# A change to a kernel

A Trainium2 kernel in raw Bass. Each change is traced through the code before it is run; then its result is given, and at the end why.

## The inputs

The reference program's inputs, by name, type and shape:

~~~text
r_bottom_output: float32 [512, 128]
ids: int32 [512, 26]
tbl_0: float32 [125000, 128]
tbl_1: float32 [1000, 128]
tbl_2: float32 [1000, 128]
tbl_3: float32 [12500, 128]
tbl_4: float32 [1000, 128]
tbl_5: float32 [1000, 128]
tbl_6: float32 [12500, 128]
tbl_7: float32 [1250, 128]
tbl_8: float32 [12500, 128]
tbl_9: float32 [12500, 128]
tbl_10: float32 [12500, 128]
tbl_11: float32 [1000, 128]
tbl_12: float32 [1250, 128]
tbl_13: float32 [1000, 128]
tbl_14: float32 [1000, 128]
tbl_15: float32 [12500, 128]
tbl_16: float32 [1000, 128]
tbl_17: float32 [12500, 128]
tbl_18: float32 [1250, 128]
tbl_19: float32 [12500, 128]
tbl_20: float32 [12500, 128]
tbl_21: float32 [1250, 128]
tbl_22: float32 [1000, 128]
tbl_23: float32 [1000, 128]
tbl_24: float32 [1000, 128]
tbl_25: float32 [1000, 128]
W_top1: float32 [479, 512]
b_top1: float32 [512]
W_top2: float32 [512, 256]
b_top2: float32 [256]
W_top3: float32 [256, 1]
~~~

## The kernel

This version passes the check below.

~~~python
import concourse.bass as bass
from concourse import mybir
from contextlib import ExitStack
BATCH, DIM, TABLES = 512, 128, 26
FEATURES = TABLES + 1
SLOTS = 32
TILE = 128
TILES = BATCH // TILE
HID1, HID2 = 512, 256
TURN = 4
STRIPS = 4
STRIP_ITEMS = TILE // STRIPS
BANDS = (FEATURES - 1) // 2
FIRSTS_PER_CHUNK = 9
CHUNKS = FEATURES // FIRSTS_PER_CHUNK
CHUNK_ROWS = FIRSTS_PER_CHUNK * BANDS
BIAS_ROW = CHUNK_ROWS
SMALL = [1, 2, 4, 5, 11, 13, 14, 16, 22, 23, 24, 25]
BIG = [7, 12]
BIG_COUPLE = 2
PICKED = SMALL[:2 * BIG_COUPLE] + BIG + SMALL[2 * BIG_COUPLE:]
PICKS = len(PICKED)
COUPLES = PICKS // 2
GATHERED = [f for f in range(TABLES) if f not in PICKED]
ORDER = PICKED + GATHERED
SMALL_ROWS, BIG_ROWS = 1000, 1250
RPP, BIG_RPP = -(-SMALL_ROWS // 128), -(-BIG_ROWS // 128)
RAWS = 3
WARM_UP = 14
HALF = RPP // 2
FIRST_G = 1 + PICKS
TURNS = [list(range(i, min(i + TURN, FEATURES))) for i in range(FIRST_G, FEATURES, TURN)]
NT = len(TURNS)
def rpp(i):
    return BIG_RPP if i // 2 == BIG_COUPLE else RPP
def places(i):
    half = rpp(i) // 2
    return list(range(half, rpp(i))) + list(range(1, half)) + [0]
def dve_onehots(j):
    return sum((2 if k == 0 else 1) * (rpp(2 * k) - 1) for k in range(j))
def act_onehots(j):
    return sum(2 if k == 0 else 1 for k in range(j))
AFTER_PICK = {2: [(0, 0)], 3: [(0, 1)], 4: [(0, 2)], 6: [(1, 0)], 7: [(1, 1)], 8: [(1, 2)], 10: [(2, 0)], 11: [(2, 1)],
              13: [(2, 2)]}
TAIL_TURNS = [(3, 0), ("z", 0), (3, 1), ("z", 1), (3, 2), ("z", 2), ("z", 3)]
TURN_ORDER = [rows for i in range(PICKS) for rows in AFTER_PICK.get(i, [])] + TAIL_TURNS
PLACE = {what: n for n, what in enumerate(TURN_ORDER)}
BY_ACT = [n < len(TURN_ORDER) - len(TAIL_TURNS) for n in range(len(TURN_ORDER))]
COPIES = [BY_ACT[:n + 1].count(BY_ACT[n]) for n in range(len(TURN_ORDER))]
def dlrm_tower(nc, bottom_turned, ids, picked_ids, picked, tables, w1, w2, b2, w3, out):
    f32, f32r, i32 = mybir.dt.float32, mybir.dt.float32r, mybir.dt.int32
    ALU, ACT = mybir.AluOpType, mybir.ActivationFunctionType
    with ExitStack() as ctx:
        def sb(name, shape, dt=f32):
            return ctx.enter_context(nc.sbuf_tensor(name, shape, dt))
        def ps(name, shape):
            return ctx.enter_context(nc.psum_tensor(name, shape, f32))
        def sem(name):
            return ctx.enter_context(nc.semaphore(name))
        ids_all = sb("ids_all", [128, TILES, TABLES], i32)
        ids_wide = [sb(f"ids_wide{i}", [128, 2, BATCH], i32) for i in range(2)]
        row_int = sb("row_int", [128, RPP + BIG_RPP], i32)
        row_of = sb("row_of", [128, RPP + BIG_RPP])
        minus_row = sb("minus_row", [128, RPP + BIG_RPP])
        distance = sb("distance", [128, 2, BATCH])
        table_raw = [sb(f"table_raw{i}", [128, BIG_RPP, DIM]) for i in range(RAWS)]
        table_hi = [sb(f"table_hi{i}", [128, BIG_RPP, DIM], f32r) for i in range(2)]
        table_lo = [sb(f"table_lo{i}", [128, BIG_RPP, DIM], f32r) for i in range(2)]
        onehot = [sb(f"onehot{i}", [128, RPP, 2, BATCH], f32r) for i in range(2)]
        bottom_t = sb("bottom_t", [128, BATCH])
        rows = [sb(f"rows{i}", [128, FEATURES - FIRST_G, DIM]) for i in range(2)]
        features = sb("features", [128, BATCH // 2, FEATURES, 2])
        grams = sb("grams", [128, FEATURES - 1 + BANDS, SLOTS])
        bands = [sb(f"bands{i}", [128, CHUNKS, CHUNK_ROWS]) for i in range(2)]
        pairs = [sb(f"pairs{i}", [128, CHUNKS, TILE]) for i in range(2)]
        ident = sb("ident", [128, 128])
        with nc.sbuf_tensor("onehot_far", [128, BIG_RPP - RPP, 2, BATCH], f32r) as onehot_far:
            pass
        w1_sb = sb("w1_sb", [128, CHUNKS + 1, HID1])
        w2_sb = sb("w2_sb", [128, HID1 // 128, HID2])
        b2_sb = sb("b2_sb", [128, HID2 // 128])
        w3_sb = sb("w3_sb", [128, HID2 // 128])
        h1 = sb("h1", [128, HID1 // 128, TILE])
        h2 = sb("h2", [128, HID2 // 128, TILE])
        y_sb = distance[0:1, 0, :]
        turn_ps = [ps(f"turn_ps{i}", [128, TURN, TILE]) for i in range(2)]
        prod_ps = [ps(f"prod_ps{i}", [128, STRIP_ITEMS, SLOTS]) for i in range(2)]
        mlp_ps = [ps(f"mlp_ps{i}", [128, 4, TILE]) for i in range(2)]
        pick_ps = mlp_ps
        def first_row(i):
            return RPP if rpp(i) > RPP else 0
        def onehot_of(i, c):
            if c < RPP:
                return onehot[i // 2 % 2][:, c, :, :]
            return onehot_far[:, c - RPP, :, :]
        ids_in = sem("ids_in")
        first_wide_in = sem("first_wide_in")
        wide_in = [sem(f"wide_in{i}") for i in range(2)]
        first_half_in = sem("first_half_in")
        first_hi_ready = sem("first_hi_ready")
        first_lo_ready = sem("first_lo_ready")
        table_in = [sem(f"table_in{i}") for i in range(RAWS)]
        bottom_in = sem("bottom_in")
        w1_in = sem("w1_in")
        mlp_in = sem("mlp_in")
        rows_in = [[sem(f"rows_in{i}_{g}") for g in range(NT)] for i in range(2)]
        ident_zero = sem("ident_zero")
        ident_ready = sem("ident_ready")
        row_int_ready = sem("row_int_ready")
        row_of_ready = sem("row_of_ready")
        minus_row_ready = sem("minus_row_ready")
        distance_ready = sem("distance_ready")
        onehot_act = sem("onehot_act")
        hi_ready = sem("hi_ready")
        lo_ready = sem("lo_ready")
        onehot_ready = sem("onehot_ready")
        picked_done = sem("picked_done")
        picks_ready = sem("picks_ready")
        fills_ready = sem("fills_ready")
        warm_ready = sem("warm_ready")
        bottom_ready = sem("bottom_ready")
        turned = sem("turned")
        turn_dve = sem("turn_dve")
        turn_act = sem("turn_act")
        prods_done = sem("prods_done")
        grams_ready = sem("grams_ready")
        bands_ready = sem("bands_ready")
        h1_done = sem("h1_done")
        h1_ready = sem("h1_ready")
        h2_done = sem("h2_done")
        h2_ready = sem("h2_ready")
        y_done = sem("y_done")
        y_ready = sem("y_ready")
        out_done = sem("out_done")
        block = ctx.enter_context(nc.Block())
        @block.sync
        def _(sp):
            sp.dma_start(ids_all[:], ids).then_inc(ids_in, 16)
            sp.dma_start(table_raw[0][:, HALF:RPP, :], picked[0][:, HALF:RPP, :]).then_inc(first_half_in, 16)
            sp.dma_start(table_raw[0][:, 0:HALF, :], picked[0][:, 0:HALF, :]).then_inc(table_in[0], 16)
            sp.dma_start(ids_wide[0][:, 1, :], picked_ids[0][1].partition_broadcast(128)).then_inc(wide_in[0], 16)
            for i in range(1, PICKS):
                if i % 2 == 1 and i + 1 < PICKS:
                    j = (i + 1) // 2
                    if j >= 2:
                        sp.wait_ge(onehot_ready, dve_onehots(j - 1))
                        sp.wait_ge(distance_ready, act_onehots(j - 1))
                    sp.dma_start(ids_wide[j % 2][:], picked_ids[j].partition_broadcast(128)).then_inc(wide_in[j % 2], 16)
                if i >= RAWS:
                    sp.wait_ge(lo_ready, i - RAWS + 1)
                    sp.wait_ge(hi_ready, i - RAWS + 1)
                sp.dma_start(table_raw[i % RAWS][:, 0:rpp(i), :], picked[i]).then_inc(table_in[i % RAWS], 16)
                if i == 2:
                    sp.dma_start(bottom_t[:], bottom_turned).then_inc(bottom_in, 16)
            sp.wait_ge(picked_done, 2 * BIG_COUPLE + 2)
            for c in range(CHUNKS + 1):
                sp.dma_start(w1_sb[:, c, :], w1[128 * c:128 * c + 128, :]).then_inc(w1_in, 16)
            sp.dma_start(w2_sb[:], w2.rearrange("(c p) n -> p c n", p=128)).then_inc(mlp_in, 16)
            sp.dma_start(b2_sb[:], b2).then_inc(mlp_in, 16)
            sp.dma_start(w3_sb[:], w3).then_inc(mlp_in, 16)
            sp.wait_ge(y_ready, TILES)
            sp.dma_start(out.rearrange("b n -> n b"), y_sb).then_inc(out_done, 16)
            sp.wait_ge(out_done, 16)
        @block.gpsimd
        def _(pool):
            nc.gpsimd.iota(row_int[:, 0:RPP], pattern=[[1, RPP]], base=0, channel_multiplier=RPP
                           ).then_inc(row_int_ready, 1)
            nc.gpsimd.iota(row_int[:, RPP:], pattern=[[1, BIG_RPP]], base=0, channel_multiplier=BIG_RPP
                           ).then_inc(row_int_ready, 1)
            nc.gpsimd.memset(ident[:], 0.0).then_inc(ident_zero, 1)
            pool.wait_ge(ident_zero, 1)
            nc.gpsimd.affine_select(out=ident[:], in_=ident[:], compare_op=ALU.not_equal, fill=1.0, base=0,
                                    pattern=[[-1, 128]], channel_multiplier=1).then_inc(ident_ready, 1)
            pool.wait_ge(ids_in, 16)
            for t in range(TILES):
                for g, turn in enumerate(TURNS):
                    if t >= 2:
                        pool.wait_ge(turned, PLACE[(t - 2, g)] + 1)
                    for slot in turn:
                        table = ORDER[slot - 1]
                        nc.gpsimd.indirect_dma_start(
                            out=rows[t % 2][:, slot - FIRST_G, :], out_offset=None, in_=tables[table],
                            in_offset=bass.IndirectOffsetOnAxis(ap=ids_all[:, t, table:table + 1], axis=0),
                        ).then_inc(rows_in[t % 2][g], 16)
        def copy_turned(engine_copy, n):
            what, part = TURN_ORDER[n]
            if what == "z":
                return engine_copy(pairs[part % 2][0:CHUNK_ROWS, :, :], turn_ps[n % 2][0:CHUNK_ROWS, 0:CHUNKS, :])
            slots = TURNS[part]
            dst = features[:, bass.ts(what, TILE // 2), slots[0]:slots[-1] + 1, :].rearrange("p b f i -> p f b i")
            return engine_copy(dst, turn_ps[n % 2][:, 0:len(slots), :].rearrange("p f (b i) -> p f b i", i=2))
        @block.vector
        def _(dve):
            def low_half(i, begin, end):
                return nc.vector.tensor_tensor(table_lo[i % 2][:, begin:end, :], table_raw[i % RAWS][:, begin:end, :],
                                               table_hi[i % 2][:, begin:end, :].bitcast(f32), ALU.subtract)
            def pick_operands(i):
                j = i // 2
                if i == 0:
                    dve.wait_ge(first_wide_in, 16)
                elif i == 1 or i % 2 == 0:
                    dve.wait_ge(wide_in[j % 2], 16 * (j // 2 + 1))
                if i % 2 == 0 and j >= 2:
                    dve.wait_ge(picked_done, 2 * (j - 1))
                for c in places(i)[:-1]:
                    row = row_of[:, first_row(i) + c:first_row(i) + c + 1]
                    if j == 0:
                        nc.vector.tensor_scalar(onehot[0][:, c, i, :], ids_wide[0][:, i, :], row,
                                                None, ALU.is_equal).then_inc(onehot_ready, 1)
                    elif i % 2 == 0:
                        nc.vector.tensor_scalar(onehot_of(i, c), ids_wide[j % 2][:], row,
                                                None, ALU.is_equal).then_inc(onehot_ready, 1)
                if i == 0:
                    dve.wait_ge(first_half_in, 16)
                    dve.wait_ge(first_hi_ready, 1)
                    low_half(0, HALF, RPP).then_inc(first_lo_ready, 1)
                dve.wait_ge(table_in[i % RAWS], 16 * (i // RAWS + 1))
                dve.wait_ge(hi_ready, i + 1)
                if i >= 2:
                    dve.wait_ge(picked_done, i - 1)
                low_half(i, 0, HALF if i == 0 else rpp(i)).then_inc(lo_ready, 1)
            def turn_out(n):
                dve.wait_ge(turned, n + 1)
                copy_turned(nc.vector.tensor_copy, n).then_inc(turn_dve, 1)
            def grams_out(t):
                dve.wait_ge(prods_done, t + 1)
                by_second = prod_ps[t % 2][:].rearrange("p m c -> p c m")
                if t >= 1:
                    dve.wait_ge(bands_ready, 2 * t)
                nc.vector.transpose(grams[:, 0:FEATURES - 1, :], by_second[:, 1:FEATURES, :]
                                    ).then_inc(grams_ready, 1)
                nc.vector.transpose(grams[:, FEATURES - 1:, :], by_second[:, 0:BANDS, :]
                                    ).then_inc(grams_ready, 1)
            nc.vector.memset(h1[:, 0, :], 0.0).then_inc(warm_ready, 1)
            dve.wait_ge(row_int_ready, 2)
            nc.vector.tensor_copy(row_of[:], row_int[:]).then_inc(row_of_ready, 1)
            for i in range(2):
                nc.vector.memset(pairs[i][96:128, :, :], 1.0).then_inc(fills_ready, 1)
                nc.vector.memset(prod_ps[i][:], 0.0).then_inc(fills_ready, 1)
            dve.wait_ge(row_of_ready, 1)
            for i in range(PICKS):
                pick_operands(i)
            dve.wait_ge(fills_ready, 4)
            grams_out(0)
            turn_out(PLACE[(3, 0)])
            turn_out(PLACE[("z", 0)])
            grams_out(1)
            turn_out(PLACE[(3, 1)])
            turn_out(PLACE[("z", 1)])
            grams_out(2)
            turn_out(PLACE[(3, 2)])
            turn_out(PLACE[("z", 2)])
            grams_out(3)
            turn_out(PLACE[("z", 3)])
        @block.scalar
        def _(act):
            def table_high(i):
                j = i // 2
                minus = minus_row[:, first_row(i):first_row(i) + 1]
                if i == 0:
                    act.wait_ge(first_wide_in, 16)
                elif i == 1 or i % 2 == 0:
                    act.wait_ge(wide_in[j % 2], 16 * (j // 2 + 1))
                if i % 2 == 0 and j >= 1:
                    act.wait_ge(onehot_act, act_onehots(j))
                if j == 0:
                    nc.scalar.activation(distance[:, i, :], ids_wide[0][:, i, :], ACT.Abs, bias=minus
                                         ).then_inc(distance_ready, 1)
                elif i % 2 == 0:
                    nc.scalar.activation(distance[:], ids_wide[j % 2][:], ACT.Abs, bias=minus
                                         ).then_inc(distance_ready, 1)
                if i == 0:
                    act.wait_ge(first_half_in, 16)
                    nc.scalar.copy(table_hi[0][:, HALF:RPP, :], table_raw[0][:, HALF:RPP, :]
                                   ).then_inc(first_hi_ready, 1)
                act.wait_ge(table_in[i % RAWS], 16 * (i // RAWS + 1))
                if i >= 2:
                    act.wait_ge(picked_done, i - 1)
                end = HALF if i == 0 else rpp(i)
                nc.scalar.copy(table_hi[i % 2][:, 0:end, :], table_raw[i % RAWS][:, 0:end, :]).then_inc(hi_ready, 1)
                if j == 0:
                    act.wait_ge(distance_ready, i + 1)
                    nc.scalar.activation(onehot[0][:, 0, i, :], distance[:, i, :], ACT.Relu, bias=1.0, scale=-4.0
                                         ).then_inc(onehot_act, 1)
                elif i % 2 == 0:
                    act.wait_ge(distance_ready, act_onehots(j + 1))
                    if j >= 2:
                        act.wait_ge(picked_done, 2 * (j - 1))
                    nc.scalar.activation(onehot[j % 2][:, 0, :, :], distance[:], ACT.Relu, bias=1.0, scale=-4.0
                                         ).then_inc(onehot_act, 1)
            def pick_out(i):
                act.wait_ge(picked_done, i + 1)
                nc.scalar.copy(features[:, :, 1 + i, :],
                               pick_ps[i % 2][:].rearrange("p a (b i) -> p (a b) i", i=2)
                               ).then_inc(picks_ready, 1)
            def turn_out(n):
                act.wait_ge(turned, n + 1)
                copy_turned(nc.scalar.copy, n).then_inc(turn_act, 1)
            def bands_out(t):
                gram = grams[:]
                for half, (begin, end) in enumerate(((0, 1), (1, CHUNKS))):
                    act.wait_ge(grams_ready, 2 * t + half + 1)
                    band = bass.AP(gram.tensor, gram.offset + (SLOTS + 1) * FIRSTS_PER_CHUNK * begin,
                                   [gram.ap[0], [SLOTS + 1, FIRSTS_PER_CHUNK * (end - begin)], [SLOTS, BANDS]])
                    nc.scalar.copy(bands[t % 2][:, begin:end, :].rearrange("p q (f d) -> p (q f) d", d=BANDS), band
                                   ).then_inc(bands_ready, 1)
            def h1_out(t, bank):
                act.wait_ge(h1_done, 2 * t + bank + 1)
                nc.scalar.activation(h1[:, 2 * bank:2 * bank + 2, :], mlp_ps[bank][:, 0:2, :], ACT.Relu
                                     ).then_inc(h1_ready, 1)
            def h2_out(t, bank):
                act.wait_ge(h2_done, 2 * t + bank + 1)
                nc.scalar.activation(h2[:, bank, :], mlp_ps[bank][:, 2, :], ACT.Relu, bias=b2_sb[:, bank:bank + 1]
                                     ).then_inc(h2_ready, 1)
            def y_out(t):
                act.wait_ge(y_done, t + 1)
                nc.scalar.copy(y_sb[:, bass.ts(t, TILE)], mlp_ps[0][0:1, 3, :]).then_inc(y_ready, 1)
            act.dma_start(ids_wide[0][:, 0, :], picked_ids[0][0].partition_broadcast(128)).then_inc(first_wide_in, 16)
            act.wait_ge(row_int_ready, 2)
            nc.scalar.activation(minus_row[:], row_int[:], ACT.Copy, scale=-1.0).then_inc(minus_row_ready, 1)
            act.wait_ge(minus_row_ready, 1)
            for i in range(PICKS + 2):
                if i < PICKS:
                    table_high(i)
                if i == 3:
                    act.wait_ge(bottom_in, 16)
                    nc.scalar.copy(features[:, :, 0, :], bottom_t[:].rearrange("p (b i) -> p b i", i=2)).then_inc(bottom_ready, 1)
                for rows_of in AFTER_PICK.get(i - 2, []):
                    turn_out(PLACE[rows_of])
                if 1 <= i <= PICKS:
                    pick_out(i - 1)
            act.wait_ge(fills_ready, 4)
            act.wait_ge(mlp_in, 48)
            act.wait_ge(onehot_act, act_onehots(COUPLES))
            bands_out(0)
            bands_out(1)
            h1_out(0, 0)
            h1_out(0, 1)
            h2_out(0, 0)
            h2_out(0, 1)
            y_out(0)
            bands_out(2)
            h1_out(1, 0)
            h1_out(1, 1)
            h2_out(1, 0)
            h2_out(1, 1)
            y_out(1)
            bands_out(3)
            h1_out(2, 0)
            h1_out(2, 1)
            h2_out(2, 0)
            h2_out(2, 1)
            y_out(2)
            h1_out(3, 0)
            h1_out(3, 1)
            h2_out(3, 0)
            h2_out(3, 1)
            y_out(3)
        @block.tensor
        def _(pe):
            def pick(i):
                if i == 0:
                    pe.wait_ge(first_hi_ready, 1)
                else:
                    pe.wait_ge(hi_ready, i + 1)
                if i >= 2:
                    pe.wait_ge(picks_ready, i - 1)
                acc = pick_ps[i % 2][:].rearrange("p a b -> p (a b)")
                for n, c in enumerate(places(i)):
                    if i == 0 and n == HALF:
                        pe.wait_ge(hi_ready, 1)
                    before = dve_onehots(i // 2) + (RPP - 1 if i == 1 else 0)
                    if c == 0:
                        pe.wait_ge(onehot_act, i + 1 if i < 2 else act_onehots(i // 2 + 1))
                    elif i % 2 == 0 or i == 1:
                        pe.wait_ge(onehot_ready, before + n + 1)
                    nc.tensor.matmul(acc, table_hi[i % 2][:, c, :], onehot_of(i, c)[:, i % 2, :],
                                     start=(n == 0), stop=False)
                if i == 0:
                    pe.wait_ge(first_lo_ready, 1)
                else:
                    pe.wait_ge(lo_ready, i + 1)
                for n, c in enumerate(places(i)):
                    if i == 0 and n == HALF:
                        pe.wait_ge(lo_ready, 1)
                    last = nc.tensor.matmul(acc, table_lo[i % 2][:, c, :], onehot_of(i, c)[:, i % 2, :],
                                            start=False, stop=(n == rpp(i) - 1))
                last.then_inc(picked_done, 1)
            def copied(n):
                pe.wait_ge(turn_act if BY_ACT[n] else turn_dve, COPIES[n])
            def turn_bank_free(n):
                if n >= 2:
                    copied(n - 2)
            def turn(t, g):
                n = PLACE[(t, g)]
                pe.wait_ge(rows_in[t % 2][g], 16 * len(TURNS[g]) * (t // 2 + 1))
                turn_bank_free(n)
                for i, slot in enumerate(TURNS[g]):
                    last = nc.tensor.transpose(turn_ps[n % 2][:, i, :], rows[t % 2][:, slot - FIRST_G, :], ident[:])
                last.then_inc(turned, 1)
            def products(t, half):
                if half == 0:
                    for g in range(NT):
                        copied(PLACE[(t, g)])
                    if t >= 2:
                        pe.wait_ge(grams_ready, 2 * (t - 1))
                for m in range(STRIP_ITEMS // 2 * half, STRIP_ITEMS // 2 * (half + 1)):
                    for s in range(STRIPS):
                        b = TILE * t + STRIP_ITEMS * s + m
                        item = features[:, b // 2, :, b % 2]
                        last = nc.tensor.matmul(prod_ps[t % 2][32 * s:32 * s + FEATURES, m, 0:FEATURES],
                                                item, item, start=True, stop=True)
                if half == 1:
                    last.then_inc(prods_done, 1)
            def pairs_turn(t):
                n = PLACE[("z", t)]
                turn_bank_free(n)
                for q in range(CHUNKS):
                    if q < 2:
                        pe.wait_ge(bands_ready, 2 * t + q + 1)
                    last = nc.tensor.transpose(turn_ps[n % 2][0:CHUNK_ROWS, q, :], bands[t % 2][:, q, :], ident[:])
                last.then_inc(turned, 1)
            def layer1_units(t, n, c, start, stop):
                rhs = bottom_t[:, bass.ts(t, TILE)] if c == CHUNKS else pairs[t % 2][:, c, :]
                return nc.tensor.matmul(mlp_ps[n // 2][:, n % 2, :], w1_sb[:, c, 128 * n:128 * n + 128], rhs,
                                        start=start, stop=stop, skip_group_check=True)
            def layer1(t):
                for n in (2, 3, 0, 1):
                    if n == 0 and t >= 1:
                        pe.wait_ge(y_ready, t)
                    layer1_units(t, n, CHUNKS, n % 2 == 0, False)
                copied(PLACE[("z", t)])
                for n in range(4):
                    for c in range(CHUNKS):
                        last = layer1_units(t, n, c, False, c == CHUNKS - 1)
                    if n % 2 == 1:
                        last.then_inc(h1_done, 1)
            def layer2(t):
                for m in range(2):
                    for c in range(4):
                        if m == 0 and c % 2 == 0:
                            pe.wait_ge(h1_ready, 2 * t + c // 2 + 1)
                        last = nc.tensor.matmul(mlp_ps[m][:, 2, :], w2_sb[:, c, 128 * m:128 * m + 128], h1[:, c, :],
                                                start=(c == 0), stop=(c == 3))
                    last.then_inc(h2_done, 1)
            def layer3(t):
                for m in range(2):
                    pe.wait_ge(h2_ready, 2 * t + m + 1)
                    last = nc.tensor.matmul(mlp_ps[0][0:1, 3, :], w3_sb[:, m:m + 1], h2[:, m, :],
                                            start=(m == 0), stop=(m == 1))
                last.then_inc(y_done, 1)
            pe.wait_ge(warm_ready, 1)
            for _ in range(WARM_UP):
                nc.tensor.matmul(turn_ps[0][:, 0, :], h1[:, 0, :], h1[:, 0, :], start=True, stop=True)
            for i in range(PICKS):
                pick(i)
                for rows_of in AFTER_PICK.get(i, []):
                    if rows_of == (0, 0):
                        pe.wait_ge(ident_ready, 1)
                    turn(*rows_of)
            pe.wait_ge(fills_ready, 4)
            pe.wait_ge(bottom_ready, 1)
            pe.wait_ge(picks_ready, PICKS)
            products(0, 0)
            products(0, 1)
            turn(3, 0)
            products(1, 0)
            pairs_turn(0)
            products(1, 1)
            turn(3, 1)
            pe.wait_ge(w1_in, 16 * (CHUNKS + 1))
            pe.wait_ge(mlp_in, 48)
            layer1(0)
            products(2, 0)
            pairs_turn(1)
            layer2(0)
            layer3(0)
            products(2, 1)
            turn(3, 2)
            layer1(1)
            products(3, 0)
            pairs_turn(2)
            layer2(1)
            layer3(1)
            products(3, 1)
            layer1(2)
            pairs_turn(3)
            layer2(2)
            layer3(2)
            layer1(3)
            layer2(3)
            layer3(3)
_GATHERED = [f"tbl_{f}" for f in GATHERED]
def kernel(**inputs):
    import numpy as _np
    import concourse.bacc as _bacc
    from concourse import mybir as _mybir
    from concourse.bass_utils import run_bass_kernel_spmd as _run
    arrays = {n: _np.ascontiguousarray(inputs[n]) for n in ["W_top2"] + _GATHERED}
    arrays["bottom_turned"] = _np.ascontiguousarray(_np.asarray(inputs["r_bottom_output"]).T)
    for n in ("b_top2", "W_top3"):
        arrays[n] = _np.ascontiguousarray(_np.asarray(inputs[n]).reshape(HID2 // 128, 128).T)
    ids = _np.asarray(inputs["ids"])
    arrays["picked_ids"] = _np.ascontiguousarray(ids[:, PICKED].T).reshape(COUPLES, 2, BATCH)
    small = _np.zeros((len(SMALL), 128 * RPP, DIM), _np.float32)
    for i, f in enumerate(SMALL):
        small[i, :SMALL_ROWS] = _np.asarray(inputs[f"tbl_{f}"])
    arrays["picked_small"] = small.reshape(len(SMALL), 128, RPP, DIM)
    big = _np.zeros((len(BIG), 128 * BIG_RPP, DIM), _np.float32)
    for i, f in enumerate(BIG):
        big[i, :BIG_ROWS] = _np.asarray(inputs[f"tbl_{f}"])
    arrays["picked_big"] = big.reshape(len(BIG), 128, BIG_RPP, DIM)
    arrays["ids"] = _np.ascontiguousarray(ids.reshape(TILES, TILE, TABLES).transpose(1, 0, 2))
    w = _np.asarray(inputs["W_top1"])
    w1 = _np.zeros(((CHUNKS + 1) * 128, HID1), w.dtype)
    pair_row = _np.zeros((FEATURES, FEATURES), _np.int64)
    first, second = _np.triu_indices(FEATURES, k=1)
    pair_row[first, second] = pair_row[second, first] = _np.arange(len(first))
    feature = _np.array([0] + [1 + f for f in ORDER])
    one = _np.repeat(_np.arange(FEATURES), BANDS)
    other = (one + 1 + _np.tile(_np.arange(BANDS), FEATURES)) % FEATURES
    for q in range(CHUNKS):
        part = slice(CHUNK_ROWS * q, CHUNK_ROWS * (q + 1))
        w1[128 * q:128 * q + CHUNK_ROWS] = w[pair_row[feature[one[part]], feature[other[part]]]]
    w1[BIAS_ROW] = _np.asarray(inputs["b_top1"])
    w1[128 * CHUNKS:] = w[len(first):]
    arrays["W_top1"] = w1
    nc = _bacc.Bacc("TRN2", target_bir_lowering=False, num_devices=1)
    ap = {n: nc.dram_tensor(f"in_{n}_dram", a.shape, _mybir.dt.from_np(a.dtype), kind="ExternalInput").ap()
          for n, a in arrays.items()}
    out = nc.dram_tensor("out_0_dram", (BATCH, 1), _mybir.dt.float32, kind="ExternalOutput").ap()
    dlrm_tower(nc, ap["bottom_turned"], ap["ids"], ap["picked_ids"],
               [ap["picked_big"][BIG.index(f)] if f in BIG else ap["picked_small"][SMALL.index(f)] for f in PICKED],
               {f: ap[f"tbl_{f}"] for f in GATHERED}, ap["W_top1"], ap["W_top2"],
               ap["b_top2"], ap["W_top3"], out)
    r = _run(nc, [{f"in_{n}_dram": a for n, a in arrays.items()}], core_ids=[0])
    return r.results[0]["out_0_dram"]
~~~

## The check

Each version is built for the chip and then run in the instruction-level simulator with its race detector on. The run must end, and the outputs must be finite and agree with the reference within bounds. A version can fail by a data race, a semaphore race, a deadlock, NaN or inf, wrong values, a read of memory that it has not written, or a refusal by the build. The simulator fills memory that was never written with NaN and refuses most reads of bytes that still belong to an earlier tile. The race detector takes semaphore waits and drains, with what follows from them, as order. Queue order serves between TensorE's matmuls and transposes, except in the row-tile case below; on another engine it does not order a compute instruction's write after an earlier compute instruction's read, whatever the distance. It also counts as data races, when nothing orders them, two engines on one PSUM bank and 32-partition quadrant, reads included; two matmuls from different row tiles of one tiling mode into one bank and quadrant; and two Pool instructions in which different Q7 cores both read or both write the same 16 partitions, the cores being counted from each operand's start partition. A wait on an engine's compute instruction covers its earlier compute instructions. Most reads of SBUF or PSUM bytes last written under another tensor's name are refused, padding included.

## Change 1, to the kernel above

~~~diff
--- before.py
+++ after.py
@@ -16,32 +16,45 @@
 CHUNK_ROWS = FIRSTS_PER_CHUNK * BANDS
 BIAS_ROW = CHUNK_ROWS
 SMALL = [1, 2, 4, 5, 11, 13, 14, 16, 22, 23, 24, 25]
-BIG = [7, 12]
-BIG_COUPLE = 2
-PICKED = SMALL[:2 * BIG_COUPLE] + BIG + SMALL[2 * BIG_COUPLE:]
+BIG = [7, 12, 18]
+BIG_PICKS = [4, 5, 14]
+PICKED = SMALL[:4] + BIG[:2] + SMALL[4:] + BIG[2:]
 PICKS = len(PICKED)
-COUPLES = PICKS // 2
+WHOLE = PICKS - 2
+PARTS = [(i, 0, 2) for i in range(WHOLE)] + [(WHOLE, 0, 1), (WHOLE + 1, 0, 1), (WHOLE, 1, 2), (WHOLE + 1, 1, 2)]
+SIDE = 256
+COUPLES = -(-PICKS // 2)
 GATHERED = [f for f in range(TABLES) if f not in PICKED]
 ORDER = PICKED + GATHERED
 SMALL_ROWS, BIG_ROWS = 1000, 1250
 RPP, BIG_RPP = -(-SMALL_ROWS // 128), -(-BIG_ROWS // 128)
 RAWS = 3
 WARM_UP = 14
+NARROW = (0, 1, 14)
+ACT_SHARE = {}
 HALF = RPP // 2
 FIRST_G = 1 + PICKS
 TURNS = [list(range(i, min(i + TURN, FEATURES))) for i in range(FIRST_G, FEATURES, TURN)]
 NT = len(TURNS)
 def rpp(i):
-    return BIG_RPP if i // 2 == BIG_COUPLE else RPP
+    return BIG_RPP if i in BIG_PICKS else RPP
+def leads(i):
+    return i in NARROW or i % 2 == 0
 def places(i):
     half = rpp(i) // 2
     return list(range(half, rpp(i))) + list(range(1, half)) + [0]
-def dve_onehots(j):
-    return sum((2 if k == 0 else 1) * (rpp(2 * k) - 1) for k in range(j))
-def act_onehots(j):
-    return sum(2 if k == 0 else 1 for k in range(j))
-AFTER_PICK = {2: [(0, 0)], 3: [(0, 1)], 4: [(0, 2)], 6: [(1, 0)], 7: [(1, 1)], 8: [(1, 2)], 10: [(2, 0)], 11: [(2, 1)],
-              13: [(2, 2)]}
+def act_chunks(i):
+    return places(i)[rpp(i) - ACT_SHARE.get(i, 1):]
+def dve_chunks(i):
+    return places(i)[:rpp(i) - ACT_SHARE.get(i, 1)]
+def dve_onehots(i):
+    return sum(len(dve_chunks(k)) for k in range(i) if leads(k))
+def act_onehots(i):
+    return sum(len(act_chunks(k)) for k in range(i) if leads(k))
+def leader(i):
+    return i if leads(i) else i - 1
+AFTER_PICK = {2: [(0, 0)], 3: [(0, 1)], 4: [(0, 2)], 6: [(1, 0)], 7: [(1, 1)], 8: [(1, 2)], 9: [(2, 0)], 11: [(2, 1)],
+              12: [(2, 2)]}
 TAIL_TURNS = [(3, 0), ("z", 0), (3, 1), ("z", 1), (3, 2), ("z", 2), ("z", 3)]
 TURN_ORDER = [rows for i in range(PICKS) for rows in AFTER_PICK.get(i, [])] + TAIL_TURNS
 PLACE = {what: n for n, what in enumerate(TURN_ORDER)}
@@ -89,10 +102,18 @@
         pick_ps = mlp_ps
         def first_row(i):
             return RPP if rpp(i) > RPP else 0
-        def onehot_of(i, c):
+        def compared(i, c):
+            if i in NARROW:
+                return onehot[i // 2 % 2][:, c % RPP, i % 2 + c // RPP, :]
             if c < RPP:
                 return onehot[i // 2 % 2][:, c, :, :]
             return onehot_far[:, c - RPP, :, :]
+        def onehot_of(i, c):
+            return compared(i, c) if i in NARROW else compared(i, c)[:, i % 2, :]
+        def ids_of(i):
+            return ids_wide[i // 2 % 2][:, i % 2, :] if i in NARROW else ids_wide[i // 2 % 2][:]
+        def distance_of(i):
+            return distance[:, i % 2, :] if i in NARROW else distance[:]
         ids_in = sem("ids_in")
         first_wide_in = sem("first_wide_in")
         wide_in = [sem(f"wide_in{i}") for i in range(2)]
@@ -135,24 +156,28 @@
         block = ctx.enter_context(nc.Block())
         @block.sync
         def _(sp):
+            def wide_ids(j):
+                tables_of = min(2, PICKS - 2 * j)
+                sp.dma_start(ids_wide[j % 2][:, 0:tables_of, :], picked_ids[2 * j:2 * j + tables_of].partition_broadcast(128)
+                             ).then_inc(wide_in[j % 2], 16)
             sp.dma_start(ids_all[:], ids).then_inc(ids_in, 16)
             sp.dma_start(table_raw[0][:, HALF:RPP, :], picked[0][:, HALF:RPP, :]).then_inc(first_half_in, 16)
             sp.dma_start(table_raw[0][:, 0:HALF, :], picked[0][:, 0:HALF, :]).then_inc(table_in[0], 16)
-            sp.dma_start(ids_wide[0][:, 1, :], picked_ids[0][1].partition_broadcast(128)).then_inc(wide_in[0], 16)
+            sp.dma_start(ids_wide[0][:, 1, :], picked_ids[1].partition_broadcast(128)).then_inc(wide_in[0], 16)
             for i in range(1, PICKS):
                 if i % 2 == 1 and i + 1 < PICKS:
                     j = (i + 1) // 2
                     if j >= 2:
-                        sp.wait_ge(onehot_ready, dve_onehots(j - 1))
-                        sp.wait_ge(distance_ready, act_onehots(j - 1))
-                    sp.dma_start(ids_wide[j % 2][:], picked_ids[j].partition_broadcast(128)).then_inc(wide_in[j % 2], 16)
+                        sp.wait_ge(onehot_ready, dve_onehots(2 * j - 2))
+                        sp.wait_ge(distance_ready, act_onehots(2 * j - 2))
+                    wide_ids(j)
                 if i >= RAWS:
                     sp.wait_ge(lo_ready, i - RAWS + 1)
                     sp.wait_ge(hi_ready, i - RAWS + 1)
                 sp.dma_start(table_raw[i % RAWS][:, 0:rpp(i), :], picked[i]).then_inc(table_in[i % RAWS], 16)
                 if i == 2:
                     sp.dma_start(bottom_t[:], bottom_turned).then_inc(bottom_in, 16)
-            sp.wait_ge(picked_done, 2 * BIG_COUPLE + 2)
+            sp.wait_ge(picked_done, BIG_PICKS[1] + 1)
             for c in range(CHUNKS + 1):
                 sp.dma_start(w1_sb[:, c, :], w1[128 * c:128 * c + 128, :]).then_inc(w1_in, 16)
             sp.dma_start(w2_sb[:], w2.rearrange("(c p) n -> p c n", p=128)).then_inc(mlp_in, 16)
@@ -198,17 +223,13 @@
                 j = i // 2
                 if i == 0:
                     dve.wait_ge(first_wide_in, 16)
-                elif i == 1 or i % 2 == 0:
+                elif leads(i):
                     dve.wait_ge(wide_in[j % 2], 16 * (j // 2 + 1))
                 if i % 2 == 0 and j >= 2:
                     dve.wait_ge(picked_done, 2 * (j - 1))
-                for c in places(i)[:-1]:
-                    row = row_of[:, first_row(i) + c:first_row(i) + c + 1]
-                    if j == 0:
-                        nc.vector.tensor_scalar(onehot[0][:, c, i, :], ids_wide[0][:, i, :], row,
-                                                None, ALU.is_equal).then_inc(onehot_ready, 1)
-                    elif i % 2 == 0:
-                        nc.vector.tensor_scalar(onehot_of(i, c), ids_wide[j % 2][:], row,
+                if leads(i):
+                    for c in dve_chunks(i):
+                        nc.vector.tensor_scalar(compared(i, c), ids_of(i), row_of[:, first_row(i) + c:first_row(i) + c + 1],
                                                 None, ALU.is_equal).then_inc(onehot_ready, 1)
                 if i == 0:
                     dve.wait_ge(first_half_in, 16)
@@ -254,21 +275,25 @@
             turn_out(PLACE[("z", 3)])
         @block.scalar
         def _(act):
+            def ids_distance(i, n):
+                j = i // 2
+                if n == 0:
+                    if i == 0:
+                        act.wait_ge(first_wide_in, 16)
+                    else:
+                        act.wait_ge(wide_in[j % 2], 16 * (j // 2 + 1))
+                if i >= 2 or n >= 1:
+                    act.wait_ge(onehot_act, act_onehots(i) + n)
+                row = first_row(i) + act_chunks(i)[n]
+                nc.scalar.activation(distance_of(i), ids_of(i), ACT.Abs, bias=minus_row[:, row:row + 1]
+                                     ).then_inc(distance_ready, 1)
+            def near_onehots(i, n):
+                act.wait_ge(distance_ready, act_onehots(i) + n + 1)
+                if n == 0 and i >= 4:
+                    act.wait_ge(picked_done, 2 * (i // 2 - 1))
+                nc.scalar.activation(compared(i, act_chunks(i)[n]), distance_of(i), ACT.Relu, bias=1.0, scale=-4.0
+                                     ).then_inc(onehot_act, 1)
             def table_high(i):
-                j = i // 2
-                minus = minus_row[:, first_row(i):first_row(i) + 1]
-                if i == 0:
-                    act.wait_ge(first_wide_in, 16)
-                elif i == 1 or i % 2 == 0:
-                    act.wait_ge(wide_in[j % 2], 16 * (j // 2 + 1))
-                if i % 2 == 0 and j >= 1:
-                    act.wait_ge(onehot_act, act_onehots(j))
-                if j == 0:
-                    nc.scalar.activation(distance[:, i, :], ids_wide[0][:, i, :], ACT.Abs, bias=minus
-                                         ).then_inc(distance_ready, 1)
-                elif i % 2 == 0:
-                    nc.scalar.activation(distance[:], ids_wide[j % 2][:], ACT.Abs, bias=minus
-                                         ).then_inc(distance_ready, 1)
                 if i == 0:
                     act.wait_ge(first_half_in, 16)
                     nc.scalar.copy(table_hi[0][:, HALF:RPP, :], table_raw[0][:, HALF:RPP, :]
@@ -278,20 +303,20 @@
                     act.wait_ge(picked_done, i - 1)
                 end = HALF if i == 0 else rpp(i)
                 nc.scalar.copy(table_hi[i % 2][:, 0:end, :], table_raw[i % RAWS][:, 0:end, :]).then_inc(hi_ready, 1)
-                if j == 0:
-                    act.wait_ge(distance_ready, i + 1)
-                    nc.scalar.activation(onehot[0][:, 0, i, :], distance[:, i, :], ACT.Relu, bias=1.0, scale=-4.0
-                                         ).then_inc(onehot_act, 1)
-                elif i % 2 == 0:
-                    act.wait_ge(distance_ready, act_onehots(j + 1))
-                    if j >= 2:
-                        act.wait_ge(picked_done, 2 * (j - 1))
-                    nc.scalar.activation(onehot[j % 2][:, 0, :, :], distance[:], ACT.Relu, bias=1.0, scale=-4.0
-                                         ).then_inc(onehot_act, 1)
-            def pick_out(i):
-                act.wait_ge(picked_done, i + 1)
-                nc.scalar.copy(features[:, :, 1 + i, :],
-                               pick_ps[i % 2][:].rearrange("p a (b i) -> p (a b) i", i=2)
+            def operands(i):
+                if leads(i):
+                    ids_distance(i, 0)
+                table_high(i)
+                if leads(i):
+                    near_onehots(i, 0)
+                    for n in range(1, len(act_chunks(i))):
+                        ids_distance(i, n)
+                        near_onehots(i, n)
+            def pick_out(part):
+                i, begin, end = PARTS[part]
+                act.wait_ge(picked_done, part + 1)
+                nc.scalar.copy(features[:, SIDE // 2 * begin:SIDE // 2 * end, 1 + i, :],
+                               pick_ps[i % 2][:, 2 * begin:2 * end, :].rearrange("p a (b i) -> p (a b) i", i=2)
                                ).then_inc(picks_ready, 1)
             def turn_out(n):
                 act.wait_ge(turned, n + 1)
@@ -315,24 +340,33 @@
             def y_out(t):
                 act.wait_ge(y_done, t + 1)
                 nc.scalar.copy(y_sb[:, bass.ts(t, TILE)], mlp_ps[0][0:1, 3, :]).then_inc(y_ready, 1)
-            act.dma_start(ids_wide[0][:, 0, :], picked_ids[0][0].partition_broadcast(128)).then_inc(first_wide_in, 16)
+            act.dma_start(ids_wide[0][:, 0, :], picked_ids[0].partition_broadcast(128)).then_inc(first_wide_in, 16)
             act.wait_ge(row_int_ready, 2)
             nc.scalar.activation(minus_row[:], row_int[:], ACT.Copy, scale=-1.0).then_inc(minus_row_ready, 1)
             act.wait_ge(minus_row_ready, 1)
-            for i in range(PICKS + 2):
-                if i < PICKS:
-                    table_high(i)
+            for i in range(WHOLE + 1):
+                operands(i)
                 if i == 3:
                     act.wait_ge(bottom_in, 16)
                     nc.scalar.copy(features[:, :, 0, :], bottom_t[:].rearrange("p (b i) -> p b i", i=2)).then_inc(bottom_ready, 1)
                 for rows_of in AFTER_PICK.get(i - 2, []):
                     turn_out(PLACE[rows_of])
-                if 1 <= i <= PICKS:
+                if 1 <= i < WHOLE:
                     pick_out(i - 1)
+            ids_distance(PICKS - 1, 0)
+            near_onehots(PICKS - 1, 0)
+            table_high(PICKS - 1)
+            pick_out(WHOLE - 1)
+            for rows_of in AFTER_PICK.get(WHOLE - 1, []):
+                turn_out(PLACE[rows_of])
+            pick_out(WHOLE)
+            pick_out(WHOLE + 1)
+            pick_out(WHOLE + 2)
             act.wait_ge(fills_ready, 4)
             act.wait_ge(mlp_in, 48)
-            act.wait_ge(onehot_act, act_onehots(COUPLES))
+            act.wait_ge(onehot_act, act_onehots(PICKS))
             bands_out(0)
+            pick_out(WHOLE + 3)
             bands_out(1)
             h1_out(0, 0)
             h1_out(0, 1)
@@ -358,33 +392,36 @@
             y_out(3)
         @block.tensor
         def _(pe):
-            def pick(i):
+            def acc(i, begin, end):
+                return pick_ps[i % 2][:, 2 * begin:2 * end, :].rearrange("p a b -> p (a b)")
+            def pick_high(part):
+                i, begin, end = PARTS[part]
                 if i == 0:
                     pe.wait_ge(first_hi_ready, 1)
-                else:
+                elif begin == 0:
                     pe.wait_ge(hi_ready, i + 1)
-                if i >= 2:
+                if i >= 2 and begin == 0:
                     pe.wait_ge(picks_ready, i - 1)
-                acc = pick_ps[i % 2][:].rearrange("p a b -> p (a b)")
                 for n, c in enumerate(places(i)):
                     if i == 0 and n == HALF:
                         pe.wait_ge(hi_ready, 1)
-                    before = dve_onehots(i // 2) + (RPP - 1 if i == 1 else 0)
-                    if c == 0:
-                        pe.wait_ge(onehot_act, i + 1 if i < 2 else act_onehots(i // 2 + 1))
-                    elif i % 2 == 0 or i == 1:
-                        pe.wait_ge(onehot_ready, before + n + 1)
-                    nc.tensor.matmul(acc, table_hi[i % 2][:, c, :], onehot_of(i, c)[:, i % 2, :],
-                                     start=(n == 0), stop=False)
+                    if begin == 0 and leads(i) and c in dve_chunks(i):
+                        pe.wait_ge(onehot_ready, dve_onehots(i) + n + 1)
+                    elif begin == 0 and leads(i):
+                        pe.wait_ge(onehot_act, act_onehots(i) + act_chunks(i).index(c) + 1)
+                    nc.tensor.matmul(acc(i, begin, end), table_hi[i % 2][:, c, :], onehot_of(i, c)[:, SIDE * begin:SIDE * end],
+                                     start=(n == 0), stop=False, skip_group_check=True)
+            def pick_low(part):
+                i, begin, end = PARTS[part]
                 if i == 0:
                     pe.wait_ge(first_lo_ready, 1)
-                else:
+                elif begin == 0:
                     pe.wait_ge(lo_ready, i + 1)
                 for n, c in enumerate(places(i)):
                     if i == 0 and n == HALF:
                         pe.wait_ge(lo_ready, 1)
-                    last = nc.tensor.matmul(acc, table_lo[i % 2][:, c, :], onehot_of(i, c)[:, i % 2, :],
-                                            start=False, stop=(n == rpp(i) - 1))
+                    last = nc.tensor.matmul(acc(i, begin, end), table_lo[i % 2][:, c, :], onehot_of(i, c)[:, SIDE * begin:SIDE * end],
+                                            start=False, stop=(n == rpp(i) - 1), skip_group_check=True)
                 last.then_inc(picked_done, 1)
             def copied(n):
                 pe.wait_ge(turn_act if BY_ACT[n] else turn_dve, COPIES[n])
@@ -452,24 +489,34 @@
             pe.wait_ge(warm_ready, 1)
             for _ in range(WARM_UP):
                 nc.tensor.matmul(turn_ps[0][:, 0, :], h1[:, 0, :], h1[:, 0, :], start=True, stop=True)
-            for i in range(PICKS):
-                pick(i)
+            for i in range(WHOLE):
+                pick_high(i)
+                pick_low(i)
                 for rows_of in AFTER_PICK.get(i, []):
                     if rows_of == (0, 0):
                         pe.wait_ge(ident_ready, 1)
                     turn(*rows_of)
+            pick_high(WHOLE)
+            pick_low(WHOLE)
+            pick_high(WHOLE + 1)
+            pick_low(WHOLE + 1)
+            pick_high(WHOLE + 2)
             pe.wait_ge(fills_ready, 4)
             pe.wait_ge(bottom_ready, 1)
-            pe.wait_ge(picks_ready, PICKS)
+            pe.wait_ge(picks_ready, WHOLE + 2)
             products(0, 0)
+            pick_low(WHOLE + 2)
             products(0, 1)
+            pick_high(WHOLE + 3)
             turn(3, 0)
             products(1, 0)
+            pick_low(WHOLE + 3)
             pairs_turn(0)
             products(1, 1)
             turn(3, 1)
             pe.wait_ge(w1_in, 16 * (CHUNKS + 1))
             pe.wait_ge(mlp_in, 48)
+            pe.wait_ge(picks_ready, WHOLE + 4)
             layer1(0)
             products(2, 0)
             pairs_turn(1)
@@ -501,7 +548,7 @@
     for n in ("b_top2", "W_top3"):
         arrays[n] = _np.ascontiguousarray(_np.asarray(inputs[n]).reshape(HID2 // 128, 128).T)
     ids = _np.asarray(inputs["ids"])
-    arrays["picked_ids"] = _np.ascontiguousarray(ids[:, PICKED].T).reshape(COUPLES, 2, BATCH)
+    arrays["picked_ids"] = _np.ascontiguousarray(ids[:, PICKED].T)
     small = _np.zeros((len(SMALL), 128 * RPP, DIM), _np.float32)
     for i, f in enumerate(SMALL):
         small[i, :SMALL_ROWS] = _np.asarray(inputs[f"tbl_{f}"])
~~~

### Trace

1. The diff, hunk by hunk.
- Constants: 15 picks (BIG gains table 18 as pick 14), WHOLE=13, `PARTS` of 17 entries, NARROW, shares, counting helpers, AFTER_PICK moved.
- `compared`, `onehot_of`, `ids_of`, `distance_of`: views of `onehot`, `ids_wide`, `distance`.
- sync: `wide_ids(j)`, new counts, `picked_done` wait for w1.
- vector: loop over `dve_chunks`.
- scalar: `ids_distance`, `near_onehots`, `operands`, `pick_out(part)`, and a new tail of calls.
- tensor: `pick` split into `pick_high` and `pick_low` over column halves of `pick_ps`, interleaved with `products`.
- host: `picked_ids` becomes [15, 512].

2. Constants. PICKED holds 4+2+8+1=15 entries, so index 14 is table 18, matching BIG_PICKS. PARTS[0..12] are whole; 13=(13,0,1), 14=(14,0,1), 15=(13,1,2), 16=(14,1,2). Eleven tables are gathered, FIRST_G=16, and the turns are 16-19, 20-23, 24-26, so NT=3. TURN_ORDER still has nine ACT turns plus seven. `rows` shrinks and nothing else grows, so no space sum is needed.

3. Views. Do chunks 8 and 9 of pick 14 fit? `onehot[1][:, c % RPP, 0 + c // RPP, :]` puts them at (0,1) and (1,1), distinct from 0..7 at side 0. `onehot_far`, whose bytes are reused by `w1_sb`, is used only by picks 4 and 5. The w1 load waits `picked_done` >= 6, which closes it.

4. sync. At i=13, j=7, `tables_of` is 1, and ids_wide[1][:,0:1,:] receives picked_ids[14:15]. It waits for dve_onehots(12) and act_onehots(12), covering couple 5, the last user. wide_in[1] reaches 64 for couples 1, 3, 5, 7, and the readers wait 16*(7//2+1)=64. At j=2 the waits are 14 and 2, covering picks 0 and 1. table_raw[2] for pick 14 waits lo and hi >= 12; table_in[2] reaches 80 for picks 2, 5, 8, 11, 14.

5. vector. Pick 14 waits `picked_done` >= 12, so picks 10 and 11 are done with onehot[1]. Nine chunks are written. `low_half(14)` waits `picked_done` >= 13, so pick 12 is done with table_lo[0]. Late parts 15 and 16 read tables that no further pick overwrites.

6. scalar operands. For i=1, `distance[:,1,:]` is disjoint from i=0's half and its Relu waits distance_ready >= 2. For i=14, onehot_act >= 8 protects `distance`, then distance_ready >= 9. y_sb aliases distance[0:1,0,:]; the wait act_onehots(15)=9 precedes y_out. All closed.

7. Progress. ACT's loop reaches pick_out(11) at i=12. At i=13 only operands(13) and the (2,1) turn remain. table_high(14) needs picked_done >= 13; part 12 needs picks_ready >= 11, already given. PE's part 14 needs picks_ready >= 13 and hi_ready 15: ACT issues table_high(14), then pick_out(12). PE's products need picks_ready >= 15, given by pick_out(14) once picked_done reaches 15. pick_out(15) needs part 15's low half, issued after products(0,0). bands_out(0) needs products(0,1), then pick_out(16) needs pick_low(16). No cycle appears.

8. Moved turns. (2,0) after pick 9 waits copied((1,1)), which ACT issues at i=9; its operands(9) need only picked_done >= 8. (2,2) after pick 12 waits copied((2,0)), at i=11. Both proceed.

9. Tensor waits per chunk. For pick 14, n in 0..8 waits dve_onehots(14)+n+1 and c=0 waits onehot_act 9, in the producer's order. Pick 13 relies on pick 12's waits on the same queue.

10. Column halves in PSUM. mlp_ps[1] is [128, 4, 128] fp32, 2048 bytes, one bank. Part 13 fills [:,0:2,:] and part 15 fills [:,2:4,:] of that same bank. ACT reads part 13 by `pick_out(WHOLE)`, after picked_done >= 14. What holds part 15's matmuls back from that read? In `pick_high`, the bank guard is `if i >= 2 and begin == 0: pe.wait_ge(picks_ready, i - 1)`. With begin=1 it is skipped, as are the hi_ready and one-hot waits. pick_high(15) therefore issues with no wait of its own.

11. Does an earlier PE wait imply the order? After part 13, PE runs part 14 with hi_ready >= 15, picks_ready >= 13, onehot_ready, onehot_act >= 9 and lo_ready >= 15. On ACT, near_onehots(14), table_high(14) and pick_out(12) all precede pick_out(13), which would bring picks_ready to 14. The value 13 needs only pick_out(12), so none of these covers pick_out(13). DVE's lo_ready 15 depends on hi_ready 15 and picked_done 13, also earlier. `pe.wait_ge(picks_ready, WHOLE + 2)`, value 15, comes only after `pick_high(WHOLE + 2)`.

12. So an ACT read of mlp_ps[1] on all 128 partitions and PE writes to that bank are unordered. Disjoint columns do not help: the Trainium skill's PSUM page states that two engines on one bank and quadrant collide, whatever columns they touch, and that the guard must be by bank. Twenty half-width matmuls of part 14 lie between in time, but that gives no semaphore order.

13. Start flag. pick_high(15) with start=True clears bank 1's bits; part 13's group is already complete, so its data stays. pick_high(16) clears bank 0 after picks_ready >= 15. pick_low(15) comes after that wait too. Values would come out right.

14. Remaining reads. products(0) and products(1) use items b < 256, which the first halves cover. layer1(0) and products(2) follow picks_ready >= 17, so the second halves and both banks are safe. The 256-column operands are legal, and the host's [15,512] array fits the indexing.

15. Weighing. Shapes, counts, values and progress close. One fault stands: PE's part 15 high matmuls against ACT's pick_out of part 13 in the bank of mlp_ps[1]. It is missing from the order graph on every schedule, so a race detector is expected to report a PSUM bank conflict. The forecast is a data race.

Verdict before the run: it fails with a data race (chance of passing: 8 in 100).

### Result

The version failed with a data race.

~~~text
PsumBankConflict: PSUM bank conflict (core 0): PE WRITE(mlp_ps1) and the earlier Activation READ(mlp_ps1) both use PSUM bank 7, partitions 0-31, and nothing orders them: the earlier instruction is Activation instruction #60 and engine PE is only synchronized with Activation instructions through #58.
Prior Instruction I-603 : ACT TensorCopy wait:S[picked_done]>=14 out=[dt.float32@features_set+28:[[13824, 128], [54, 128], [1, 2]]] in=[dt.float32@mlp_ps1_set:[[512, 128], [1, 256]]]  update:S[picks_ready]++1
Current Instruction I-1109 :  PE Matmult out=[dt.float32@mlp_ps1_set+256:[[512, 128], [1, 256]]] in=[dt.float32r@onehot0_set+4864:[[8192, 128], [1, 256]], dt.float32r@table_hi1_set+512:[[1280, 128], [1, 128]]] start_tensor_calc=True stop_tensor_calc=False tile_size=(128, 128) tile_position=(0, 0) 
~~~

## Trying a fix

Steps 10 to 12 found this fault: ACT I-603 is pick_out(13), PE I-1109 is part 15's first high matmul, both in mlp_ps1, bank 7. The repair must wait for picks_ready >= 14; indexing the bank guard by part supplies it and covers part 16 too.

~~~diff
--- before.py
+++ after.py
@@ -401,6 +401,6 @@
                 elif begin == 0:
                     pe.wait_ge(hi_ready, i + 1)
-                if i >= 2 and begin == 0:
-                    pe.wait_ge(picks_ready, i - 1)
+                if part >= 2:
+                    pe.wait_ge(picks_ready, part - 1)
                 for n, c in enumerate(places(i)):
                     if i == 0 and n == HALF:
~~~

Parts 2 to 14 keep their counts, since part equals i there. Part 15 now waits for 14 and part 16 for 15, each covering the last reader of its bank. The new risk is a deadlock, but pick_out(13) needs only picked_done >= 14, which part 13's low half gives earlier. The later reads wait for picks_ready >= 17. A second fault hidden by this stop remains possible but none shows in the counts. Chance of passing: 91 in 100.

The patched version passed the check.

The run confirms that the patched guard orders part 15 after `pick_out(13)` and that no second fault hid behind it; the patched version was not run on a chip. The patch cures the fault, giving up the overlap of part 15's high matmuls with `pick_out(13)`. "needs only picked_done >= 14" is false: the (2, 2) turn copy, waiting for `turned` of 9, stands before it on ACT; PE issues that turn before part 13. A wait for `picks_ready` of `WHOLE + 1` before `pick_high(WHOLE + 2)` would also serve.

## Why change 1 failed

The rule comes from the Trainium skill's PSUM page: two engines on one bank and quadrant collide even at disjoint columns, so the guard goes by bank. On trn2 a collision raises an error and can spoil the read. Before the change, every whole pick from the third on waited for `picks_ready` of `i - 1`, the copy of the previous pick in its bank. Whether the two accesses overlap in time on a chip was not tested.

The trace in hindsight. Steps 10 and 11 decided it, and step 12 named the bank rule. Step 8 is false where it says "its operands(9) need only picked_done >= 8": `table_high(9)` also waits `table_in[0]` for 16 * (9 // 3 + 1) = 64. Its conclusion survives: that load waits for `lo_ready` and `hi_ready` of 7, and the id waits just before it on the sync queue, for `dve_onehots(8)` and `act_onehots(8)`, cover only work for picks up to 6. The patched version's pass supports the trace's closings on progress, counts and values in the simulator, because the repair changes only this guard.

To carry over. When one accumulation is split into column parts that share a PSUM bank and quadrant and are issued at different times, check that the other engine's read of the earlier part and the later part's matmuls are ordered, by a wait of their own or by one that an earlier instruction on the queue already made. A guard counted by item and skipped for later parts gives no such order; recount it by part or add a wait that does.
